# Second MoE matmul with full-row w2 pieces and a split-K partial, the gather buffers moved onto xT, and the expert schedule retimed

A Trainium2 kernel in raw Bass for eight cores, reviewed for correctness before it was run.

## The reference

~~~python
import numpy as np
import jax
import jax.numpy as jnp
def _softmax(x, axis=-1):
    return jax.nn.softmax(x, axis=axis)
def _gelu(x):
    return jax.nn.gelu(x, approximate=True)
def _silu(x):
    return jax.nn.silu(x)
def _sigmoid(x):
    return jax.nn.sigmoid(x)
def _layernorm(x, axis=-1, eps=1e-5):
    m = jnp.mean(x, axis=axis, keepdims=True)
    v = jnp.var(x, axis=axis, keepdims=True)
    return (x - m) / jnp.sqrt(v + eps)
def _scatter_add(tgt, idx, src, axis=0):
    return tgt.at[idx].add(src)
def _segment_sum(src, seg, n):
    return jax.ops.segment_sum(src, seg, n)
kernel_name = 'mk_prb_d1_jaxref_1024_1d85bb'
def setup_inputs(seed: int = 0):
    np.random.seed(seed)
    _w = jnp.asarray
    def _L0_attn_setup():
        import jax, jax.numpy as jnp
        import numpy as np
        B, T, DM, H, D = (2, 4096, 1024, 16, 64)
        HD = H * D
        PHASE_SCALE = 10.0
        def _multiscale_phasors(num_heads, head_dim):
            d = np.arange(head_dim, dtype=np.float32) / head_dim
            base = 10000.0 ** (-d)
            head_scale = 2.0 ** (-np.arange(num_heads, dtype=np.float32))
            return jnp.asarray(2.0 * np.pi * head_scale[:, None] * base[None, :], dtype=jnp.float32)
        def _holo_fused_step(v, binder, probe):
            mem = jnp.cumsum(v * binder, axis=1)
            t = v.shape[1]
            scale = jnp.sqrt(jnp.arange(1, t + 1, dtype=jnp.float32))[None, :, None, None]
            return jnp.real(mem * probe) / scale
        key = jax.random.key(seed)
        k0, k1, k2, k3 = jax.random.split(key, 4)
        x = jax.random.normal(k0, (B, T, DM), jnp.float32)
        Wk = jax.random.normal(k1, (DM, HD), jnp.float32) / np.float32(np.sqrt(DM))
        Wv = jax.random.normal(k2, (DM, HD), jnp.float32) / np.float32(np.sqrt(DM))
        Wo = jax.random.normal(k3, (HD, DM), jnp.float32) / np.float32(np.sqrt(HD))
        gate = jnp.full((H, 2), 0.5, jnp.float32)
        freqs = _multiscale_phasors(H, D)
        return {'x': x, 'Wk': Wk, 'Wv': Wv, 'Wo': Wo, 'gate': gate, 'freqs': freqs}
    _L0_attn_in = _L0_attn_setup()
    def _L0_ffn_setup():
        import jax, jax.numpy as jnp
        import numpy as np
        NUM_EXPERTS = 8
        N_EMBD = 1024
        D_FF = 4 * N_EMBD
        B, S = (4, 2048)
        key = jax.random.key(seed)
        ks = jax.random.split(key, 6)
        x = jax.random.normal(ks[0], (B, S, N_EMBD), dtype=jnp.float32)
        gate_w = jax.random.normal(ks[1], (N_EMBD, NUM_EXPERTS), dtype=jnp.float32) * 0.02
        w1 = jax.random.normal(ks[2], (NUM_EXPERTS, N_EMBD, D_FF), dtype=jnp.float32) * 0.02
        b1 = jnp.zeros((NUM_EXPERTS, D_FF), dtype=jnp.float32)
        w2 = jax.random.normal(ks[3], (NUM_EXPERTS, D_FF, N_EMBD), dtype=jnp.float32) * 0.02
        b2 = jnp.zeros((NUM_EXPERTS, N_EMBD), dtype=jnp.float32)
        return {'x': x, 'gate_w': gate_w, 'w1': w1, 'b1': b1, 'w2': w2, 'b2': b2}
    _L0_ffn_in = _L0_ffn_setup()
    _d = {
        "L0_attn_x": _L0_attn_in["x"],
        "L0_attn_Wk": _L0_attn_in["Wk"],
        "L0_attn_Wv": _L0_attn_in["Wv"],
        "L0_attn_Wo": _L0_attn_in["Wo"],
        "L0_attn_gate": _L0_attn_in["gate"],
        "L0_attn_freqs": _L0_attn_in["freqs"],
        "L0_ffn_gate_w": _L0_ffn_in["gate_w"],
        "L0_ffn_w1": _L0_ffn_in["w1"],
        "L0_ffn_b1": _L0_ffn_in["b1"],
        "L0_ffn_w2": _L0_ffn_in["w2"],
        "L0_ffn_b2": _L0_ffn_in["b2"],
    }
    _x0 = _d["L0_attn_x"]
    _d["L0_attn_x"] = jax.random.normal(jax.random.fold_in(jax.random.key(seed), 1), (4, 4096, 1024), dtype=_x0.dtype)
    del _x0
    return _d
def reference(L0_attn_x, L0_attn_Wk, L0_attn_Wv, L0_attn_Wo, L0_attn_gate, L0_attn_freqs, L0_ffn_gate_w, L0_ffn_w1, L0_ffn_b1, L0_ffn_w2, L0_ffn_b2):
    def _L0_attn_ref(x, Wk, Wv, Wo, gate, freqs):
        import jax, jax.numpy as jnp
        import numpy as np
        B, T, DM, H, D = (2, 4096, 1024, 16, 64)
        HD = H * D
        PHASE_SCALE = 10.0
        def _multiscale_phasors(num_heads, head_dim):
            d = np.arange(head_dim, dtype=np.float32) / head_dim
            base = 10000.0 ** (-d)
            head_scale = 2.0 ** (-np.arange(num_heads, dtype=np.float32))
            return jnp.asarray(2.0 * np.pi * head_scale[:, None] * base[None, :], dtype=jnp.float32)
        def _holo_fused_step(v, binder, probe):
            mem = jnp.cumsum(v * binder, axis=1)
            t = v.shape[1]
            scale = jnp.sqrt(jnp.arange(1, t + 1, dtype=jnp.float32))[None, :, None, None]
            return jnp.real(mem * probe) / scale
        Bb, Tt, _ = x.shape
        k_real = (x @ Wk).reshape(Bb, Tt, H, D)
        v = (x @ Wv).reshape(Bb, Tt, H, D).astype(jnp.complex64)
        k = jnp.exp(1j * (k_real * PHASE_SCALE))
        t = jnp.arange(Tt, dtype=jnp.float32)
        rotors = jnp.exp(1j * (t[:, None, None] * freqs))[None]
        out_pos = _holo_fused_step(v, rotors, jnp.conj(rotors))
        k_shifted = jnp.roll(k, 1, axis=1).at[:, 0].set(0.0)
        out_assoc = _holo_fused_step(v, jnp.conj(k_shifted), k)
        g_pos = gate[:, 0][None, None, :, None]
        g_assoc = gate[:, 1][None, None, :, None]
        out = out_pos * g_pos + out_assoc * g_assoc
        return out.reshape(Bb, Tt, HD) @ Wo
    def _L0_ffn_ref(x, gate_w, w1, b1, w2, b2):
        import jax, jax.numpy as jnp
        import numpy as np
        NUM_EXPERTS = 8
        N_EMBD = 1024
        D_FF = 4 * N_EMBD
        B, S = (4, 2048)
        Bb, Ss, D = x.shape
        x_flat = x.reshape(-1, D)
        router_logits = x_flat @ gate_w
        router_probs = jax.nn.softmax(router_logits, axis=-1)
        expert_idx = jnp.argmax(router_probs, axis=-1)
        expert_w = jnp.take_along_axis(router_probs, expert_idx[:, None], axis=1)[:, 0]
        out = jnp.zeros_like(x_flat)
        for e in range(NUM_EXPERTS):
            h = jax.nn.gelu(x_flat @ w1[e] + b1[e], approximate=False)
            y = h @ w2[e] + b2[e]
            sel = expert_idx == e
            out = out + jnp.where(sel, expert_w, 0.0)[:, None] * y
        return out.reshape(Bb, Ss, D)
    x = L0_attn_x
    xn = _layernorm(x, axis=-1)
    x = x + _L0_attn_ref(xn, L0_attn_Wk, L0_attn_Wv, L0_attn_Wo, L0_attn_gate, L0_attn_freqs) + _L0_ffn_ref(xn, L0_ffn_gate_w, L0_ffn_w1, L0_ffn_b1, L0_ffn_w2, L0_ffn_b2)
    return x
~~~

## The kernel before

This version passed the check below.

Parts that the change does not touch are left out, as marked.

~~~python
import contextlib
import numpy as np
import ml_dtypes
import concourse.bass as bass
import concourse.mybir as mybir
from concourse.bass_utils import run_bass_kernel_spmd
F32 = mybir.dt.float32
BF16 = mybir.dt.bfloat16
I32 = mybir.dt.int32
AF = mybir.ActivationFunctionType
ALU = mybir.AluOpType
AX = mybir.AxisListType
P = 128
KT = 8
DM = KT * P
NCT = 32
DFF = NCT * P
NE = 8
NLT = 16
TOWN = NLT * P
RT = 96
CAP = 3 * RT
XROWS = NE * CAP
LAST = (NE - 1) * CAP
CH = 512
LR = 256
NRING = 6
NCS = 3
NRES = 13
NYG = 4
MAGIC = 12582912.0
INV_2PI = 0.15915493667125702
C1 = 6.28125
C2 = 0.0019353071795864769
PI_LO = 3.1415925025939941
PI_HALF = 1.5707963267948966
PSC = 10.0 * INV_2PI
TURN = 6.283184
class Line:
    def __init__(self, sem):
        self.sem, self.n, self.q = sem, 0, []
    def op(self, fn, *toks):
        self.n += 1
        self.q.append((toks, fn, self.sem, 1))
        return (self.sem, self.n)
    def quiet(self, fn, *toks):
        self.q.append((toks, fn, None, 0))
    def dma(self, slot, fn, *toks):
        slot.n += 16
        self.q.append((toks, fn, slot.sem, 16))
        return (slot.sem, slot.n)
    def run(self, eng):
        seen = {}
        for toks, fn, sem, step in self.q:
            for tok in toks:
                if tok is not None and seen.get(id(tok[0]), 0) < tok[1]:
                    seen[id(tok[0])] = tok[1]
                    eng.wait_ge(tok[0], tok[1])
            ins = fn(eng)
            if sem is not None:
                ins.then_inc(sem, step)
class Slot:
    def __init__(self, sem):
        self.sem, self.n = sem, 0
    def tok(self):
        return (self.sem, self.n)
def build_program():
    nc = bass.Bass("TRN2", target_bir_lowering=False)
    ein = lambda nm, shp, dt=F32: nc.dram_tensor(nm, shp, dt, kind="ExternalInput")
# ... lines 70 to 73 left out
    wo = ein("wo", [DM, DM])
    w1 = ein("w1", [NE, DM, DFF])
    w2 = ein("w2", [NE, DFF, DM])
    cf_d = ein("cf", [P, 640])
    cb_d = ein("cb", [P, 384], BF16)
    tau_d = ein("tau", [1, LR])
    io_d = ein("io", [1, CAP])
    out_d = nc.dram_tensor("out", [TOWN, DM], F32, kind="ExternalOutput")
    xr_d = nc.dram_tensor("xr", [TOWN, DM], BF16)
    y_d = nc.dram_tensor("ys", [1 + LAST, DM], BF16)
    ym_d = nc.dram_tensor("ym", [1 + XROWS, DM], BF16)
    wt_d = nc.dram_tensor("wt", [TOWN, 1], F32)
    es = contextlib.ExitStack()
    at = [16512]
    def sb(nm, cols, dt=F32, off=None):
        size = cols * (4 if dt in (F32, I32) else 2)
        if off is None:
            off = at[0]
            at[0] += (size + 31) // 32 * 32
        return nc.alloc_sbuf_tensor_at(nm, [P, cols], dt, offset=off), off
    wks, final_off = sb("wks", KT * DM, BF16)
    wvs, _ = sb("wvs", KT * DM, BF16)
    rot, _ = sb("rot", KT * 2 * LR)
    cs = []
    cs_off = at[0]
    for k in range(NCS):
        cs.append(sb("cs%d" % k, 2 * (CH + 1))[0])
    vb = [sb("vb%d" % k, CH, BF16)[0] for k in range(NCS)]
    xT, _ = sb("xT", KT * CH, BF16)
    wos = sb("wos", KT * DM, BF16, final_off)[0]
    assert at[0] - final_off >= 2 * KT * DM + 4096 * NRES
    resf = [sb("resf%d" % i, DM, F32, final_off + 2 * KT * DM + 4096 * i)[0]
            for i in range(NRES)]
    ring = []
    ring_off = at[0]
    for k in range(NRING):
        ring.append(sb("ring%d" % k, 8 * CH, BF16)[0])
    hT, hT_off = sb("hT", NCT * CAP, BF16)
    xn32 = sb("xn32", KT * CH, F32, hT_off)[0]
    xsT, xsT_off = sb("xsT", KT * CAP, BF16)
    yT, yT_off = sb("yT", KT * CAP, BF16)
    iot = sb("iot", CAP, F32, yT_off)[0]
    xsr, xsr_off = sb("xsr", 3 * DM, BF16)
    yr = xsr
    xnb = [sb("xnb%d" % k, DM, BF16, xsr_off + 2048 * k)[0] for k in range(3)]
    pp, pp_off = sb("pp", 4 * CH)
    pth = sb("pth", KT * LR, F32, pp_off)[0]
    pn = sb("pn", KT * LR, F32, cs_off)[0]
    lgT = sb("lgT", CH, F32, cs_off + 4 * KT * LR)[0]
    r1 = at[0]
    z = [sb("z%d" % k, KT * CH, BF16)[0] for k in range(4)]
    yg = [sb("yg%d" % k, DM, BF16)[0] for k in range(NYG)]
    fxn = yg[2:]
    poh = [sb("poh%d" % i, CAP, BF16, r1 + 24576 + 2 * CAP * i)[0] for i in range(NLT)]
    assert 2 * CAP * NLT <= 8192 + 4096
    xt = [sb("xt%d" % k, DM, F32, r1 + 4096 * k)[0] for k in range(4)]
    xnf = [sb("xnf%d" % k, DM, F32, r1 + 16384 + 4096 * k)[0] for k in range(2)]
    stg = sb("stg", KT * CH, BF16, r1 + 24576)[0]
    cf, _ = sb("cfs", 640)
    cb, _ = sb("cbs", 384, BF16)
    gws = cf[:, 576:640]
    tau, tau_off = sb("tau_s", LR)
    one, _ = sb("one", 8)
    st, _ = sb("st", 2 * 12)
    mv, _ = sb("mv", 2 * 4)
    al, _ = sb("al", KT * 8)
    cpos, _ = sb("cpos", KT * 2)
    cas, _ = sb("cas", KT * 2)
    bnd, _ = sb("bnd", KT * 2)
    m2, _ = sb("m2", 4)
    m4, _ = sb("m4", 2)
    ra, rb, rc, rm = [sb("r%s" % c, NLT * NE, F32, xsT_off + 512 * k)[0]
                      for k, c in enumerate("abcm")]
    ohb, inc, car = [sb("r%s" % c, NLT * NE, BF16, xsT_off + 2048 + 256 * k)[0]
                     for k, c in enumerate("oic")]
    ohp, _ = sb("ohp", NLT * 2 * NE, BF16)
    rd4, _ = sb("rd4", 64)
# ... lines 151 to 163 left out
    zrow, _ = sb("zrow", 64, BF16)
    assert at[0] <= nc.sbuf_usable_end, at[0]
    ident = cf[:, 0:128]
    FC, GP, GA, RS, BM, PC, TR, TI, DESC, EC = 128, 136, 144, 152, 168, 169, 170, 176, 192, 200
    B1, B2 = 208, 464
    identb = cb[:, 0:128]
    trib = cb[:, 128:256]
    onesb = cb[:, 256:384]
    ps = lambda nm: es.enter_context(nc.psum_tensor(nm, [P, CH], F32))
    yb = [ps("yb%d" % k) for k in range(4)]
    wb = [ps("wb%d" % k) for k in range(4)]
    bank_free = [()] * 4
# ... lines 176 to 180 left out
    sem = lambda nm: es.enter_context(nc.semaphore(nm))
    T, V, S = Line(sem("t")), Line(sem("v")), Line(sem("s"))
    Y, G = Line(sem("y")), Line(sem("g"))
# ... lines 184 to 187 left out
    d_rw = [slot("rw%d" % k) for k in range(2)]
    d_io, d_wkv, d_wo, d_xs, d_ys = [slot(n) for n in ("io", "wkv", "wo", "xs", "ys")]
    d_ring = [slot("ring%d" % k) for k in range(NRING)]
    d_rf = [slot("rf%d" % k) for k in range(NRES)]
    d_out = [slot("out%d" % k) for k in range(NRES)]
    d_yg = [slot("yg%d" % k) for k in range(NYG)]
    d_z, d_wt, d_w7, d_og, d_fin = [slot(n) for n in ("z", "wt", "w7", "og", "fin")]
    def ap(t, off, dims):
        return bass.AP(t, off, dims)
    t_set = Y.dma(d_set, lambda e: e.dma_start(cf[:], cf_d[:, :]))
    t_set = Y.dma(d_set, lambda e: e.dma_start(cb[:], cb_d[:, :]))
    t_set = Y.dma(d_set, lambda e: e.dma_start(
        tau[:], ap(tau_d, 0, [[0, P], [1, LR]])))
    for k, val in enumerate((MAGIC, PI_HALF, 0.0, 1e-5)):
        V.op(lambda e, k=k, val=val: e.memset(one[:, k:k + 1], val))
    V.op(lambda e: e.memset(cpos[:], 0.0))
# ... lines 204 to 209 left out
    c_magic, c_half, c_zero = one[:, 0:1], one[:, 1:2], one[:, 2:3]
    for t_ in (y_d, ym_d):
        Y.dma(d_z, lambda e, t_=t_: e.dma_start(
            ap(t_, 0, [[64, 16], [1, 64]]), zrow[0:16, :]), t_ini)
    def load_iota(*toks):
        return Y.dma(d_io, lambda e: e.dma_start(
            iot[:], ap(io_d, 0, [[0, P], [1, CAP]])), *toks)
    rv3 = lambda half: ap(rot, half * LR, [[KT * 2 * LR, P], [2 * LR, KT], [1, LR]])
    t_r = [None]
    def rotor(j0, n):
# ... lines 220 to 226 left out
        t = V.op(lambda e: e.tensor_scalar(
            pn[:, q], pth[:, q], INV_2PI, MAGIC, ALU.mult, ALU.add), t)
        t = V.op(lambda e: e.tensor_scalar(pn[:, q], pn[:, q], MAGIC, None, ALU.subtract), t)
        t = V.op(lambda e: e.scalar_tensor_tensor(
            r, w3_(pn), -C1, w3_(pth), ALU.mult, ALU.add), t)
        t = V.op(lambda e: e.scalar_tensor_tensor(r, w3_(pn), -C2, r, ALU.mult, ALU.add), t)
        t_r[0] = V.op(lambda e: e.tensor_scalar(r, r, PI_LO, -PI_LO, ALU.min, ALU.max), t)
    col = lambda a: al[:, a * KT:(a + 1) * KT]
    t = V.op(lambda e: e.tensor_scalar(col(0), cf[:, FC:FC + KT], float(LR), None, ALU.mult), t_set)
    t = V.op(lambda e: e.tensor_scalar(col(1), col(0), INV_2PI, MAGIC, ALU.mult, ALU.add), t)
    t = V.op(lambda e: e.tensor_scalar(col(1), col(1), MAGIC, None, ALU.subtract), t)
    t = V.op(lambda e: e.scalar_tensor_tensor(col(2), col(1), -C1, col(0), ALU.mult, ALU.add), t)
    t = V.op(lambda e: e.scalar_tensor_tensor(col(2), col(1), -C2, col(2), ALU.mult, ALU.add), t)
    t_a = V.op(lambda e: e.tensor_scalar(col(2), col(2), PI_LO, -PI_LO, ALU.min, ALU.max), t)
    t_al2 = [None]
    def rotor_sines():
        t1 = S.op(lambda e: e.activation(rv3(0), rv3(1), AF.Abs), t_r[0])
        t2 = S.op(lambda e: e.activation(col(3), col(2), AF.Abs), t_a)
        S.op(lambda e: e.activation(rv3(0), rv3(0), AF.Sin, bias=c_half, scale=-1.0), t1, t_ini)
        S.op(lambda e: e.activation(rv3(1), rv3(1), AF.Sin))
        S.op(lambda e: e.activation(col(4), col(3), AF.Sin, bias=c_half, scale=-1.0), t2)
        t_al = S.op(lambda e: e.activation(col(5), col(2), AF.Sin))
        t_al2[0] = V.op(lambda e: e.tensor_scalar(col(6), col(5), -1.0, None, ALU.mult), t_al)
        carry_t[0] = t_al2[0]
    carry_t = [None]
    ca = lambda j: al[:, 4 * KT + j:4 * KT + j + 1]
    sa = lambda j: al[:, 5 * KT + j:5 * KT + j + 1]
    nsa = lambda j: al[:, 6 * KT + j:6 * KT + j + 1]
    w3 = lambda t_: ap(t_, 0, [[KT * DM, P], [DM, KT], [1, DM]])
    wsrc = lambda t_: ap(t_, 0, [[DM, P], [DM * P, KT], [1, DM]])
    pieces = []
    for e_ in range(NE):
        for q in range(8):
            pieces.append((ap(w1, e_ * DM * DFF + (q % 2) * 4 * P * DFF + (q // 2) * DM,
                              [[DFF, P], [DFF * P, 4], [1, DM]]), 4, DM))
        for h in range(2):
            for q in range(4):
                pieces.append((ap(w2, e_ * DFF * DM + q * KT * P * DM + h * CH,
                                  [[DM, P], [DM * P, KT], [1, CH]]), KT, CH))
    ring_tok = {}
    ring_at = [0]
    def feed(*toks):
        n = ring_at[0]
        if n >= len(pieces):
            return
        ring_at[0] += 1
        k = n % NRING
        src, a, b = pieces[n]
        ring_tok[n] = G.dma(d_ring[k], lambda e: e.dma_start(
            ap(ring[k], 0, [[8 * CH, P], [b, a], [1, b]]), src), *toks)
    x_at = [0]
    xt_free = [None] * 4
    st_free = [None] * 2
    nf_free = [()] * 2
    fx_free = [None] * 2
    x_order = [(xown, i) for i in range(NLT)] + [(xfh, i) for i in range(NLT)]
    loaded = []
    def pull():
        k = x_at[0]
        if k < len(x_order):
            x_at[0] += 1
            s4 = k % 4
            src, row = x_order[k][0], x_order[k][1] * P
            loaded.append((k, Y.dma(
                d_xt[s4], lambda e: e.dma_start(xt[s4][:], src[row:row + P, :]), xt_free[s4])))
    def stats(k, t_x):
# ... lines 293 to 297 left out
    def rstd(k, t):
        m = 4 * (k % 2)
        t = S.op(lambda e: e.activation(mv[:, m + 3:m + 4], mv[:, m + 1:m + 2], AF.Ln,
                                        bias=one[:, 3:4]), t, t_ini)
        return S.op(lambda e: e.activation(mv[:, m + 2:m + 3], mv[:, m + 3:m + 4], AF.Exp,
                                           scale=-0.5), t)
# ... lines 304 to 311 left out
    def rows_own(i, t_nf):
        k3 = i % 3
        t_b = S.op(lambda e: e.activation(xnb[k3][:], xnf[i % 2][:], AF.Identity),
                   t_nf, xr_free[k3])
        xr_free[k3] = Y.dma(d_xr[k3], lambda e: e.dma_start(
            xr_d[i * P:(i + 1) * P, :], xnb[k3][:]), t_b)
        return t_b
    def turn_own(i, t_nf):
        s2 = i % 2
        got = []
        for h in range(2):
            kb, b, free = bank()
            for a in range(4):
# ... lines 325 to 327 left out
                if a < 3:
                    T.quiet(f, t_nf, t_set, *free)
                else:
                    t_tr = T.op(f)
            got.append((kb, b, t_tr))
        return got
    def put_own(i, got):
        ev = []
        for h, (kb, b, t_tr) in enumerate(got):
            dst = ap(xn32, 4 * h * CH + (i % 4) * P, [[KT * CH, P], [CH, 4], [1, P]])
            t_f = S.op(lambda e, d=dst, b=b: e.activation(
                d, ap(b, 0, [[CH, P], [P, 4], [1, P]]), AF.Identity), t_tr, xn32_free[0])
            bank_free[kb] = (t_f,)
            ev.append(t_f)
        return ev
    xn32_free, lgT_free, lgT_done = [None], [None], [None]
    lgp = lambda i: (yb[0], i * NE) if i < 12 else (yb[1], (i - 12) * NE)
    def logits(i0, n, ev):
        b = yb[3]
        c = slice((i0 % 4) * P, (i0 % 4 + n) * P)
        for kt in range(KT):
# ... lines 349 to 352 left out
            if kt < KT - 1:
                T.quiet(f, *ev, lgT_done[0])
            else:
                t_l = T.op(f)
        if i0 + n in (4, 8, 12):
            xn32_free[0] = t_l
        t_c = S.op(lambda e: e.activation(lgT[0:NE, c], b[0:NE, c], AF.Identity),
                   t_l, lgT_free[0])
        lgT_done[0] = t_c
# ... lines 362 to 369 left out
    def row8(t_, off, n):
        return ap(t_, off, [[64, P], [1, n], [0, NE]])
    def slots(cols, first, t, below=XROWS):
        n = cols.stop - cols.start
        q = lambda k: rd4[:, k * n:(k + 1) * n]
# ... lines 375 to 388 left out
    def lines_up(i, t):
# ... lines 390 to 394 left out
        return t_m
    def take_lists(t_m):
        part = lambda o: ap(acc, o, [[CH, RT], [2 * NE, 3], [1, NE]])
        h3 = ap(idh, 0, [[3 * NE, RT], [NE, 3], [1, NE]])
# ... lines 399 to 515 left out
    CW = CH + 1
# ... lines 517 to 572 left out
    def sums(s):
        j, sl = s % 8, s % NCS
        t = edge(s)
        def dot(o, n, x, y, to, tok):
            return V.op(lambda e: e.scalar_tensor_tensor(
                pp[:, o:o + n], x, 1.0, y, ALU.mult, ALU.mult, accum_out=to), tok)
# ... lines 579 to 592 left out
        t_e = assoc(1)
        t_e = V.op(lambda e: e.tensor_tensor(
            cas[:, 2 * j:2 * j + 2], cas[:, 2 * j:2 * j + 2], m4[:], ALU.add), t_e)
        carry_t[0] = t_e
        body_t[s] = t_e
        if s == 31:
            for c_ in (cpos, cas, bnd):
                carry_t[0] = V.op(lambda e, c_=c_: e.tensor_scalar(
                    c_[:], c_[:], cf[:, BM:BM + 1], None, ALU.mult), carry_t[0], t_e)
        yield
    def outs(s):
        c, j, sl = s // 8 - 4, s % 8, s % NCS
        t = edge(s)
        W = 4 * CH
# ... lines 607 to 612 left out
        probe = ap(cs[sl], 1, [[2 * CW, P], [CW, 2], [1, CH]])
        def scan(off, n, init, tok):
            q = pp[:, off:off + n]
            return V.op(lambda e: e.tensor_tensor_scan(
                q, q, ap(one, 2, [[8, P], [0, n]]), init, ALU.add, ALU.add), tok)
        V.op(lambda e: e.tensor_tensor(
            ap(pp, 0, [[W, P], [CH, 2], [LR, 2], [1, LR]]), v4,
# ... lines 620 to 638 left out
        q2 = lambda off: ap(pp, off, [[W, P], [CH, 2], [1, LR]])
        t1 = V.op(lambda e: e.tensor_tensor(q2(0), q2(0), q2(LR), ALU.add), t1)
        t2 = V.op(lambda e: e.tensor_tensor(
            pp[:, 2 * CH:3 * CH], pp[:, 2 * CH:3 * CH], pp[:, 3 * CH:4 * CH], ALU.add), t2)
        z_t[(c, j)] = V.op(lambda e: e.tensor_tensor(
            ap(z[c], j * CH, [[KT * CH, P], [LR, 2], [1, LR]]), q2(0),
            ap(pp, 2 * CH, [[W, P], [LR, 2], [1, LR]]), ALU.add), t2)
        yield
    def body(s):
        return sums(s) if s < 32 else outs(s)
    def unit(s):
        if s >= 1:
            sins(s - 1)
        t_u = kv(s) if s < 64 else None
        parts = body(s - 1) if s >= 1 else iter((0, 0))
        next(parts)
        if s < 64:
            rneg(s, t_u)
        next(parts)
    t_wo = [None]
    rf_t, out_t, yg_t = {}, {}, {}
    def load_wo():
        t_wo[0] = G.dma(d_wo, lambda e: e.dma_start(w3(wos), wsrc(wo)), *buf_free[0])
    def load_x(i):
        k = i % NRES
        if i < NLT:
            rf_t[i] = Y.dma(d_rf[k], lambda e: e.dma_start(
                resf[k][:], xown[i * P:(i + 1) * P, :]), body_t[63], out_t.get(i - NRES))
    def wo_part(i, h):
        c, tt, k = i // 4, i % 4, i % NRES
        kb, b, free = bank()
        for j in range(KT):
            fn = lambda e, j=j: e.matmul(
                b[:], z[c][:, j * CH + tt * P:j * CH + (tt + 1) * P],
                wos[:, j * DM + h * CH:j * DM + (h + 1) * CH],
                start=(j == 0), stop=(j == KT - 1))
            if j < KT - 1:
                T.quiet(fn, t_wo[0], z_t[(c, j)], *free)
            else:
                t_m = T.op(fn, z_t[(c, j)])
        q = resf[k][:, h * CH:(h + 1) * CH]
        t_a = V.op(lambda e: e.scalar_tensor_tensor(
            q, b[:], cf[:, RS + i:RS + i + 1], q, ALU.mult, ALU.add), t_m, rf_t[i])
        bank_free[kb] = (t_a,)
        if h == 1:
            rf_t[i] = t_a
            load_x(i + 4)
            fetch_rows(i + 2, y_d)
            if i > 0:
                add_rows(i - 1)
            if i == NLT - 1:
                add_rows(i)
    def fetch_rows(i, rows):
        if i < NLT:
            g = i % NYG
            yr_at[i] = G.dma(d_yg[g], lambda e: e.indirect_dma_start(
                out=yg[g][:], out_offset=None, in_=rows[:, :],
                in_offset=bass.IndirectOffsetOnAxis(ap=gidx[:, i:i + 1], axis=0)),
                d_ys.tok(), d_z.tok(), t_gi[0], yg_t.get(i - NYG), *fx_free)
    yr_at = {}
    def add_rows(i):
        k, g = i % NRES, i % NYG
        yg_t[i] = V.op(lambda e: e.scalar_tensor_tensor(
            resf[k][:], yg[g][:], wtok[:, i:i + 1], resf[k][:], ALU.mult, ALU.add),
            yr_at[i], rf_t[i])
        out_t[i] = Y.dma(d_out[k], lambda e: e.dma_start(
            out_d[i * P:(i + 1) * P, :], resf[k][:]), yg_t[i])
    t_gi = [None]
    xs_t = {}
    xsr_free = [()]
    xsT_free = [None]
    def load_xs(e_):
        for a in range(3):
            xs_t[e_] = G.dma(d_xs, lambda e, a=a: e.indirect_dma_start(
                out=xsr[0:RT, a * DM:(a + 1) * DM], out_offset=None, in_=xr_d[:, :],
                in_offset=bass.IndirectOffsetOnAxis(
                    ap=idx[0:RT, a * NE + e_:a * NE + e_ + 1], axis=0)),
                t_idx[0], *[d.tok() for d in d_xr], *xsr_free[0])
    xsT_t = {}
    def turn_xs(e_):
        for k0 in range(0, KT, 3):
# ... lines 720 to 722 left out
            for kt in ks:
                for a in range(3):
                    fn = lambda e, kt=kt, a=a, bb=bb, k0=k0: e.transpose(
                        bb[:, (kt - k0) * CAP + a * RT:(kt - k0) * CAP + (a + 1) * RT],
                        xsr[0:RT, a * DM + kt * P:a * DM + (kt + 1) * P], cb[0:RT, 0:RT])
                    if kt == ks[-1] and a == 2:
                        t_m = T.op(fn)
                    else:
                        T.quiet(fn, xs_t[e_], *free)
            m = len(ks)
            t_s = S.op(lambda e, k0=k0, m=m, bb=bb: e.activation(
                xsT[:, k0 * CAP:(k0 + m) * CAP], bb[:, 0:m * CAP], AF.Identity),
                t_m, xsT_free[0])
            bank_free[kb] = (t_s,)
        xsr_free[0] = (t_m,)
        xsT_t[e_] = t_s
    hT_free = [None]
    h_t = {}
    yb_free = [None] * 4
    yT_t = {}
    yr_t = {}
    def stage1(e_, at_ct):
        for q in range(4):
            n = e_ * 16 + 2 * q
            for a in range(8):
                ct = 8 * q + a
                kb, b, free = bank()
                for kt in range(KT):
                    k = (n + kt // 4) % NRING
                    fn = lambda e, kt=kt, b=b, a=a, k=k: e.matmul(
                        b[:, 0:CAP],
                        ring[k][:, (kt % 4) * DM + a * P:(kt % 4) * DM + (a + 1) * P],
                        xsT[:, kt * CAP:(kt + 1) * CAP], start=(kt == 0), stop=(kt == KT - 1))
                    if a == 7 and kt == 3:
                        t_half = T.op(fn)
                    elif kt < KT - 1:
                        T.quiet(fn, ring_tok[n + kt // 4], xsT_t[e_], *free)
                    else:
                        t_m = T.op(fn, ring_tok[n + 1])
                h_t[ct] = S.op(lambda e, b=b, ct=ct: e.activation(
                    hT[:, ct * CAP:(ct + 1) * CAP], b[:, 0:CAP], AF.Gelu,
                    bias=cf[:, B1 + e_ * NCT + ct:B1 + e_ * NCT + ct + 1]), t_m, hT_free[0])
                bank_free[kb] = (h_t[ct],)
                if ct == NCT - 1:
                    xsT_free[0] = t_m
                if a == 7:
                    feed(t_half)
                    feed(t_m)
                for fn in at_ct.get(ct, ()):
                    fn()
    def y_rows(e_, h):
        for a in range(3):
            kb, b, free = bank()
            bb = b[:].bitcast(BF16)
            for d in range(4):
                fn = lambda e, d=d, a=a, bb=bb: e.transpose(
                    bb[0:RT, d * P:(d + 1) * P],
                    yT[:, (4 * h + d) * CAP + a * RT:(4 * h + d) * CAP + (a + 1) * RT], identb)
                if d < 3:
                    T.quiet(fn, yT_t[h], *free)
                else:
                    t_m = T.op(fn)
            t_s = S.op(lambda e, bb=bb, a=a: e.activation(
                yr[0:RT, a * DM + h * CH:a * DM + (h + 1) * CH], bb[0:RT, 0:CH], AF.Identity),
                t_m, *xsr_free[0])
            bank_free[kb] = (t_s,)
            yr_t[h] = t_s
        yTr_t[h] = t_m
    yTr_t = {}
    def store_y(e_, to):
        Y.dma(d_ys, lambda e: e.dma_start(
            ap(to, (1 + e_ * CAP) * DM, [[DM, RT], [RT * DM, 3], [1, DM]]),
            ap(yr, 0, [[3 * DM, RT], [DM, 3], [1, DM]])), yr_t[0], yr_t[1])
        xsr_free[0] = (d_ys.tok(),)
    def stage2(e_, at_kc):
        for h in range(2):
            for kc in range(NCT):
                n = e_ * 16 + 8 + h * 4 + kc // 8
                k = n % NRING
                for d in range(4):
                    fn = lambda e, d=d, kc=kc, k=k: e.matmul(
                        yb[d][:, 0:CAP],
                        ring[k][:, (kc % 8) * CH + d * P:(kc % 8) * CH + (d + 1) * P],
                        hT[:, kc * CAP:(kc + 1) * CAP], start=(kc == 0), stop=(kc == NCT - 1))
                    if kc == NCT - 1 or (d == 3 and kc % 8 == 7):
                        t_m = T.op(fn, ring_tok[n], h_t[kc])
                        if kc == NCT - 1:
                            yd_t[d] = t_m
                    else:
                        T.quiet(fn, ring_tok[n], h_t[kc], yb_free[d] if kc == 0 else None)
                if kc % 8 == 7:
                    feed(t_m)
                if kc == NCT - 1:
                    for d in range(4):
                        m = 4 * h + d
                        yT_t[h] = S.op(lambda e, d=d, m=m: e.activation(
                            yT[:, m * CAP:(m + 1) * CAP], yb[d][:, 0:CAP], AF.Identity,
                            bias=cf[:, B2 + e_ * KT + m:B2 + e_ * KT + m + 1]),
                            yd_t[d], yTr_t.get(h))
                        yb_free[d] = yT_t[h]
                for fn in at_kc.get(h * NCT + kc, ()):
                    fn()
        hT_free[0] = t_m
    yd_t = {}
    og_t = [None, None]
    def weights_last():
        kb, b, free = bank()
        t = T.op(lambda e: e.transpose(b[0:NLT, 0:P], wtok[:], ident), t_gi[0], *free)
        t = S.op(lambda e: e.activation(wtT[0:NLT, :], b[0:NLT, 0:P], AF.Identity), t)
        bank_free[kb] = (t,)
        t = Y.dma(d_wt, lambda e: e.dma_start(ap(wt_d, 0, [[P, NLT], [1, P]]), wtT[0:NLT, :]), t)
        for a in range(3):
            og_t[0] = G.dma(d_w7, lambda e, a=a: e.indirect_dma_start(
                out=w7[0:RT, a:a + 1], out_offset=None, in_=wt_d[:, :],
                in_offset=bass.IndirectOffsetOnAxis(
                    ap=idx[0:RT, a * NE + NE - 1:a * NE + NE], axis=0)), t)
    def fetch_last():
        for a in range(3):
            og_t[1] = G.dma(d_og, lambda e, a=a: e.indirect_dma_start(
                out=resf[a][0:RT, :], out_offset=None, in_=out_d[:, :],
                in_offset=bass.IndirectOffsetOnAxis(
                    ap=idx[0:RT, a * NE + NE - 1:a * NE + NE], axis=0)),
                *[d.tok() for d in d_out])
    def last_rows(h):
        for a in range(3):
            kb, b, free = bank()
            bb = b[:].bitcast(BF16)
            for d in range(4):
                fn = lambda e, d=d, a=a, bb=bb: e.transpose(
                    bb[0:RT, d * P:(d + 1) * P],
                    yT[:, (4 * h + d) * CAP + a * RT:(4 * h + d) * CAP + (a + 1) * RT], identb)
                if d < 3:
                    T.quiet(fn, yT_t[h], *free)
                else:
                    t_m = T.op(fn)
            q = resf[a][0:RT, h * CH:(h + 1) * CH]
            t_v = V.op(lambda e, a=a, bb=bb, q=q: e.scalar_tensor_tensor(
                q, bb[0:RT, 0:CH], w7[0:RT, a:a + 1], q, ALU.mult, ALU.add), t_m, *og_t)
            bank_free[kb] = (t_v,)
            if h == 1:
                G.dma(d_fin, lambda e, a=a: e.indirect_dma_start(
                    out=out_d[:, :], out_offset=bass.IndirectOffsetOnAxis(
                        ap=idl[0:RT, a:a + 1], axis=0),
                    in_=resf[a][0:RT, :], in_offset=None,
                    bounds_check=TOWN - 1, oob_is_err=False), t_v)
    for _ in range(4):
        pull()
    t_io[0] = load_iota()
    st_t = {}
    def begin(n):
        if n < NLT:
            k, t_x = loaded.pop(0)
            st_t[n] = (k, stats(k, t_x))
    def end(n):
        if n < NLT:
            st_t[n] = (st_t[n][0], rstd(*st_t[n]))
    begin(0)
    end(0)
    evs, turning = {}, None
    groups = {3: (0, 4), 7: (4, 4), 11: (8, 4), 14: (12, 3), 15: (15, 1)}
# ... lines 883 to 885 left out
    for i in range(NLT):
# ... lines 887 to 892 left out
        nf_free[i % 2] = (t_b, got[1][2])
        end(i + 1)
        if turning:
            turn_logits(*turning)
            turning = None
        if i - 1 in groups and i < NLT - 1:
            turning = group(i - 1)
        evs[i] = put_own(i, got)
# ... lines 901 to 918 left out
    for i in range(12, NLT):
        t_m = lines_up(i, t_pos[i])
    take_lists(t_m)
    load_xs(0)
    turn_rows(0)
    turn_rows(1)
    fh_norm(2, 3)
    weigh()
    xsT_free[0] = t_gi[0]
    yb_free[:] = [t_gi[0]] * 4
    for _ in range(NRING - 4):
        feed()
# ... lines 931 to 934 left out
    U = lambda s: lambda: unit(s)
    L = lambda i, *nxt: lambda: (turn_rows(i), fh_norm(*nxt) if nxt else None)
    O = lambda i: lambda: own_turn(i)
    W = lambda a, b: [lambda i=i, h=h: wo_part(i, h) for i in range(a, b) for h in range(2)]
    US = lambda a, b: [U(s) for s in range(a, b)]
    OS = lambda c: [O(4 * c + a) for a in range(4)]
    mix = lambda a, b: [x for p in zip(a, b) for x in p]
    two = lambda: (load_rows(0), load_rows(1))
    load_x4 = lambda: [load_x(i) for i in range(4)]
    first = {
        0: mix(US(0, 4), [L(4), L(5, 6, 7), L(6), L(7, 8, 9)]),
        1: US(12, 16) + [L(12), U(16), L(13, 14, 15), U(17)],
# ... lines 947 to 954 left out
        0: US(4, 8) + [L(8), L(9, 10, 11), U(8), L(10), U(9), L(11, 12, 13), U(10), U(11)],
        1: [L(14), U(18), L(15), U(19), two, weights_last] + US(20, 24),
        2: US(28, 34),
        3: US(38, 40) + OS(1) + US(40, 41),
        4: US(45, 48) + OS(2) + US(48, 49),
        5: US(53, 56) + OS(3) + US(56, 57),
        6: US(61, 64) + [load_wo, U(64), load_x4],
        7: W(8, 16),
    }
    def spread(items, n, fixed=()):
        out = {}
        for k, x in fixed:
            out.setdefault(k, []).append(x)
        for k, x in enumerate(items):
            out.setdefault((2 * k + 1) * n // (2 * len(items)), []).append(x)
        return out
    for e_ in range(NE):
        fix = []
        if e_ > 0:
            fix.append((2, lambda e_=e_: (y_rows(e_ - 1, 1), store_y(e_ - 1, y_d))))
        if e_ == NE - 1:
            fix.append((2, lambda: (fetch_rows(0, y_d), fetch_rows(1, y_d))))
        else:
            fix.append((9, lambda e_=e_: load_xs(e_ + 1)))
        stage1(e_, spread(first[e_], NCT, fix))
        if e_ + 1 < NE:
            fix = [(NCT + 5, lambda e_=e_: y_rows(e_, 0)),
                   (20, lambda e_=e_: turn_xs(e_ + 1))]
            stage2(e_, spread(second[e_], 2 * NCT, fix))
        else:
            stage2(e_, spread(second[e_], NCT, [(NCT + 6, fetch_last),
                                                    (NCT + 20, lambda: last_rows(0))]))
    last_rows(1)
    def more():
        bank_free[:] = [()] * 4
        yb_free[:] = [None] * 4
        for x in (h_t, yT_t, yr_t, yTr_t, ring_tok, rf_t, out_t, yg_t):
            x.clear()
        ring_at[0] = 0
        xsr_free[0] = ()
        t_idx[0], fx_free[:] = None, [None] * 2
        all_ = slice(0, NLT)
        t = V.op(lambda e: e.tensor_scalar(base[:], base[:], float(CAP), None, ALU.add))
        t_gi[0] = slots(all_, base[:, 0:1], t)
        t_i = load_iota()
        for i in range(NLT):
            t_m = lines_up(i, mark(i, rd4[:, i:i + 1], t_gi[0], t_i))
        take_lists(t_m)
        xsT_free[0], hT_free[0] = t_idx[0], t_m
        yb_free[:] = [t_idx[0]] * 4
        def load_out(i):
            rf_t[i] = Y.dma(d_rf[i % NRES], lambda e: e.dma_start(
                resf[i % NRES][:], out_d[i * P:(i + 1) * P, :]), out_t.get(i - NRES))
        for i in range(NRES):
            load_out(i)
        for _ in range(NRING):
            feed()
        for e_ in range(NE):
            load_xs(e_)
            turn_xs(e_)
            stage1(e_, {})
            stage2(e_, {NCT + 5: [lambda e_=e_: y_rows(e_, 0)]})
            y_rows(e_, 1)
            store_y(e_, ym_d)
        for i in range(NLT):
            fetch_rows(i, ym_d)
            add_rows(i)
            if i + NRES < NLT:
                load_out(i + NRES)
    lines = [T, V, S, Y, G]
    all_slots = ([d_set, d_io, d_wkv, d_wo, d_xs, d_ys, d_z, d_wt, d_w7, d_og, d_fin]
                 + d_xt + d_xr + d_rw + d_ring + d_rf + d_out + d_yg)
    def flush():
        done = [d.tok() for d in d_out + [d_fin] if d.n]
        with nc.Block() as block:
            @block.tensor
            def _(e):
                T.run(e)
            @block.vector
            def _(e):
                V.run(e)
# ... lines 1036 to 1039 left out
            def _(e):
                G.run(e)
                for tok in done:
                    e.wait_ge(*tok)
            @block.sync
            def _(e):
                Y.run(e)
                for tok in done:
                    e.wait_ge(*tok)
    def rewind():
        nc.all_engine_barrier()
# ... lines 1051 to 1056 left out
    with es:
        flush()
        over = nc.values_load(flag[0:1, 0:1])
        with nc.If(over > 0):
            rewind()
            nc.vector.memset(base[:], 0.0)
            with nc.Fori(1, (TOWN + CAP - 1) // CAP):
                nc.all_engine_barrier()
                for x in lines:
# ... lines 1066 to 1071 left out
_NC_CACHE = {}
def _get_nc():
    if "full" not in _NC_CACHE:
        _NC_CACHE["full"] = build_program()
    return _NC_CACHE["full"]
def host_inputs(core, x_full, Wk, Wv, Wo, gate, freqs, gate_w, w1, b1, w2, b2):
    b, half = core // 2, core % 2
    f32 = np.float32
# ... lines 1080 to 1093 left out
    cf[:, 192:200] = np.arange(NE, 0, -1, dtype=f32)[None, :]
    cf[:, 200:208] = 1 + CAP * np.arange(NE, dtype=f32)[None, :]
    cf[:, 208:464] = col(b1.reshape(-1))
    cf[:, 464:528] = col(b2.reshape(-1))
# ... lines 1098 to 1102 left out
    return {
        "xown": np.ascontiguousarray(x_full[b, own0:own0 + TOWN]),
        "xfh": np.ascontiguousarray(x_full[b, 0:TOWN]),
        "wk": Wk, "wv": Wv, "wo": Wo, "w1": w1, "w2": w2,
        "cf": cf, "cb": cb.astype(ml_dtypes.bfloat16),
        "tau": np.arange(LR, dtype=f32)[None, :],
        "io": np.arange(CAP, dtype=f32)[None, :],
    }
def kernel(L0_attn_x, L0_attn_Wk, L0_attn_Wv, L0_attn_Wo, L0_attn_gate,
# ... lines 1112 to 1127 left out
~~~

## The change

The change streams w2 in contiguous 1024-wide rows instead of 512-wide column halves, so each ring piece serves both output halves. To fit six ring buffers, `stage2` runs four phases, (u,h) = (0,0), (0,1), (1,1), (1,0). The first phase is parked in an fp32 `ypart` and the last phase adds it back. The freed xT space holds four of six `yg` gather buffers, residual buffers drop to 11, `add_rows` lags by two tiles, and the `y_rows`/`store_y` hooks move to suit the new finishing order.

~~~diff
--- before.py
+++ after.py
@@ -25,10 +25,10 @@
 CH = 512
 LR = 256
 NRING = 6
 NCS = 3
-NRES = 13
-NYG = 4
+NRES = 11
+NYG = 6
 MAGIC = 12582912.0
 INV_2PI = 0.15915493667125702
 C1 = 6.28125
 C2 = 0.0019353071795864769
@@ -98,11 +98,11 @@
     cs_off = at[0]
     for k in range(NCS):
         cs.append(sb("cs%d" % k, 2 * (CH + 1))[0])
     vb = [sb("vb%d" % k, CH, BF16)[0] for k in range(NCS)]
-    xT, _ = sb("xT", KT * CH, BF16)
+    xT, xT_off = sb("xT", KT * CH, BF16)
     wos = sb("wos", KT * DM, BF16, final_off)[0]
-    assert at[0] - final_off >= 2 * KT * DM + 4096 * NRES
+    assert xT_off - final_off >= 2 * KT * DM + 4096 * NRES
     resf = [sb("resf%d" % i, DM, F32, final_off + 2 * KT * DM + 4096 * i)[0]
             for i in range(NRES)]
     ring = []
     ring_off = at[0]
@@ -121,10 +121,11 @@
     pn = sb("pn", KT * LR, F32, cs_off)[0]
     lgT = sb("lgT", CH, F32, cs_off + 4 * KT * LR)[0]
     r1 = at[0]
     z = [sb("z%d" % k, KT * CH, BF16)[0] for k in range(4)]
-    yg = [sb("yg%d" % k, DM, BF16)[0] for k in range(NYG)]
-    fxn = yg[2:]
+    ypart, _ = sb("ypart", 4 * CAP)
+    fxn = [sb("fxn%d" % k, DM, BF16)[0] for k in range(2)]
+    yg = [sb("yg%d" % k, DM, BF16, xT_off + 2048 * k)[0] for k in range(NYG - 2)] + fxn
     poh = [sb("poh%d" % i, CAP, BF16, r1 + 24576 + 2 * CAP * i)[0] for i in range(NLT)]
     assert 2 * CAP * NLT <= 8192 + 4096
     xt = [sb("xt%d" % k, DM, F32, r1 + 4096 * k)[0] for k in range(4)]
     xnf = [sb("xnf%d" % k, DM, F32, r1 + 16384 + 4096 * k)[0] for k in range(2)]
@@ -258,12 +259,11 @@
     for e_ in range(NE):
         for q in range(8):
             pieces.append((ap(w1, e_ * DM * DFF + (q % 2) * 4 * P * DFF + (q // 2) * DM,
                               [[DFF, P], [DFF * P, 4], [1, DM]]), 4, DM))
-        for h in range(2):
-            for q in range(4):
-                pieces.append((ap(w2, e_ * DFF * DM + q * KT * P * DM + h * CH,
-                                  [[DM, P], [DM * P, KT], [1, CH]]), KT, CH))
+        for q in range(8):
+            pieces.append((ap(w2, e_ * DFF * DM + q * 4 * P * DM,
+                              [[DM, P], [DM * P, 4], [1, DM]]), 4, DM))
     ring_tok = {}
     ring_at = [0]
     def feed(*toks):
         n = ring_at[0]
@@ -683,19 +683,21 @@
         if h == 1:
             rf_t[i] = t_a
             load_x(i + 4)
             fetch_rows(i + 2, y_d)
-            if i > 0:
+            if i > 1:
+                add_rows(i - 2)
+            if i == NLT - 1:
                 add_rows(i - 1)
-            if i == NLT - 1:
                 add_rows(i)
     def fetch_rows(i, rows):
         if i < NLT:
             g = i % NYG
             yr_at[i] = G.dma(d_yg[g], lambda e: e.indirect_dma_start(
                 out=yg[g][:], out_offset=None, in_=rows[:, :],
                 in_offset=bass.IndirectOffsetOnAxis(ap=gidx[:, i:i + 1], axis=0)),
-                d_ys.tok(), d_z.tok(), t_gi[0], yg_t.get(i - NYG), *fx_free)
+                d_ys.tok(), d_z.tok(), t_gi[0], yg_t.get(i - NYG), *fx_free,
+                *buf_free[0])
     yr_at = {}
     def add_rows(i):
         k, g = i % NRES, i % NYG
         yg_t[i] = V.op(lambda e: e.scalar_tensor_tensor(
@@ -793,36 +795,52 @@
         Y.dma(d_ys, lambda e: e.dma_start(
             ap(to, (1 + e_ * CAP) * DM, [[DM, RT], [RT * DM, 3], [1, DM]]),
             ap(yr, 0, [[3 * DM, RT], [DM, 3], [1, DM]])), yr_t[0], yr_t[1])
         xsr_free[0] = (d_ys.tok(),)
+    part_t = [None]
     def stage2(e_, at_kc):
-        for h in range(2):
-            for kc in range(NCT):
-                n = e_ * 16 + 8 + h * 4 + kc // 8
+        for s, (u, h) in enumerate(((0, 0), (0, 1), (1, 1), (1, 0))):
+            for c in range(NCT // 2):
+                kc = u * (NCT // 2) + c
+                n = e_ * 16 + 8 + kc // 4
                 k = n % NRING
+                first, end = c == 0 and s != 2, c == NCT // 2 - 1 and s != 1
+                used = s in (1, 3) and kc % 4 == 3
                 for d in range(4):
-                    fn = lambda e, d=d, kc=kc, k=k: e.matmul(
+                    fn = lambda e, d=d, kc=kc, k=k, h=h, first=first, end=end: e.matmul(
                         yb[d][:, 0:CAP],
-                        ring[k][:, (kc % 8) * CH + d * P:(kc % 8) * CH + (d + 1) * P],
-                        hT[:, kc * CAP:(kc + 1) * CAP], start=(kc == 0), stop=(kc == NCT - 1))
-                    if kc == NCT - 1 or (d == 3 and kc % 8 == 7):
+                        ring[k][:, (kc % 4) * DM + (4 * h + d) * P:
+                                (kc % 4) * DM + (4 * h + d + 1) * P],
+                        hT[:, kc * CAP:(kc + 1) * CAP], start=first, stop=end)
+                    if end or (d == 3 and used):
                         t_m = T.op(fn, ring_tok[n], h_t[kc])
-                        if kc == NCT - 1:
-                            yd_t[d] = t_m
+                        yd_t[d] = t_m
                     else:
-                        T.quiet(fn, ring_tok[n], h_t[kc], yb_free[d] if kc == 0 else None)
-                if kc % 8 == 7:
+                        T.quiet(fn, ring_tok[n], h_t[kc], yb_free[d] if first else None)
+                if used:
                     feed(t_m)
-                if kc == NCT - 1:
+                if end:
                     for d in range(4):
                         m = 4 * h + d
-                        yT_t[h] = S.op(lambda e, d=d, m=m: e.activation(
-                            yT[:, m * CAP:(m + 1) * CAP], yb[d][:, 0:CAP], AF.Identity,
-                            bias=cf[:, B2 + e_ * KT + m:B2 + e_ * KT + m + 1]),
-                            yd_t[d], yTr_t.get(h))
-                        yb_free[d] = yT_t[h]
-                for fn in at_kc.get(h * NCT + kc, ()):
+                        part = ypart[:, d * CAP:(d + 1) * CAP]
+                        to = yT[:, m * CAP:(m + 1) * CAP]
+                        if s < 3:
+                            t_e = S.op(lambda e, d=d, m=m, to=(to if s else part): e.activation(
+                                to, yb[d][:, 0:CAP], AF.Identity,
+                                bias=cf[:, B2 + e_ * KT + m:B2 + e_ * KT + m + 1]),
+                                yd_t[d], yTr_t.get(h) if s else part_t[0])
+                        else:
+                            t_e = V.op(lambda e, d=d, to=to, part=part: e.tensor_tensor(
+                                to, yb[d][:, 0:CAP], part, ALU.add),
+                                yd_t[d], yTr_t.get(h), part_in)
+                        yb_free[d] = t_e
+                    if s == 0:
+                        part_in = t_e
+                    else:
+                        yT_t[h] = t_e
+                for fn in at_kc.get(s * (NCT // 2) + c, ()):
                     fn()
+        part_t[0] = t_e
         hT_free[0] = t_m
     yd_t = {}
     og_t = [None, None]
     def weights_last():
@@ -858,9 +876,9 @@
             q = resf[a][0:RT, h * CH:(h + 1) * CH]
             t_v = V.op(lambda e, a=a, bb=bb, q=q: e.scalar_tensor_tensor(
                 q, bb[0:RT, 0:CH], w7[0:RT, a:a + 1], q, ALU.mult, ALU.add), t_m, *og_t)
             bank_free[kb] = (t_v,)
-            if h == 1:
+            if h == 0:
                 G.dma(d_fin, lambda e, a=a: e.indirect_dma_start(
                     out=out_d[:, :], out_offset=bass.IndirectOffsetOnAxis(
                         ap=idl[0:RT, a:a + 1], axis=0),
                     in_=resf[a][0:RT, :], in_offset=None,
@@ -969,26 +987,28 @@
             out.setdefault((2 * k + 1) * n // (2 * len(items)), []).append(x)
         return out
     for e_ in range(NE):
         fix = []
+        at_y = 12 if e_ < NE - 1 else 5
         if e_ > 0:
-            fix.append((2, lambda e_=e_: (y_rows(e_ - 1, 1), store_y(e_ - 1, y_d))))
+            fix.append((at_y, lambda e_=e_: (y_rows(e_ - 1, 0), store_y(e_ - 1, y_d))))
         if e_ == NE - 1:
-            fix.append((2, lambda: (fetch_rows(0, y_d), fetch_rows(1, y_d))))
+            fix.append((at_y, lambda: (fetch_rows(0, y_d), fetch_rows(1, y_d))))
         else:
-            fix.append((9, lambda e_=e_: load_xs(e_ + 1)))
+            fix.append((at_y + 3, lambda e_=e_: load_xs(e_ + 1)))
         stage1(e_, spread(first[e_], NCT, fix))
         if e_ + 1 < NE:
-            fix = [(NCT + 5, lambda e_=e_: y_rows(e_, 0)),
+            fix = [(53, lambda e_=e_: y_rows(e_, 1)),
                    (20, lambda e_=e_: turn_xs(e_ + 1))]
             stage2(e_, spread(second[e_], 2 * NCT, fix))
         else:
             stage2(e_, spread(second[e_], NCT, [(NCT + 6, fetch_last),
-                                                    (NCT + 20, lambda: last_rows(0))]))
-    last_rows(1)
+                                                (54, lambda: last_rows(1))]))
+    last_rows(0)
     def more():
         bank_free[:] = [()] * 4
         yb_free[:] = [None] * 4
+        part_t[0] = None
         for x in (h_t, yT_t, yr_t, yTr_t, ring_tok, rf_t, out_t, yg_t):
             x.clear()
         ring_at[0] = 0
         xsr_free[0] = ()
@@ -1012,10 +1032,10 @@
         for e_ in range(NE):
             load_xs(e_)
             turn_xs(e_)
             stage1(e_, {})
-            stage2(e_, {NCT + 5: [lambda e_=e_: y_rows(e_, 0)]})
-            y_rows(e_, 1)
+            stage2(e_, {53: [lambda e_=e_: y_rows(e_, 1)]})
+            y_rows(e_, 0)
             store_y(e_, ym_d)
         for i in range(NLT):
             fetch_rows(i, ym_d)
             add_rows(i)
~~~

## The check

The check is the build for the chip, then a run in the instruction-level simulator with its race detector on. The run must end, and the outputs must be finite and agree with the reference within bounds. The ways it can end:

A. it passes
B. a data race: two accesses to the same memory (SBUF, PSUM or DRAM) that nothing orders, a PSUM bank conflict among them
C. a semaphore race: a wait that different increments can meet, or an increment or clear that is not ordered with a wait and can change what the wait sees
D. deadlock or hang: instructions wait on each other for ever, whether the build finds the cycle, the simulator stops, or the run times out
E. NaN or inf turns up in an output or on the way
F. wrong values: finite, but they differ from the reference by more than the check allows
G. a read of memory that was never written or still holds another tile's data, or an access out of bounds
H. the build refuses the kernel: no space, an operand or instruction that the hardware rules do not allow, or a check of the builder such as low-precision accumulation
I. the chip stops the program with an error

## The review, before the run

**SBUF layout.** `xT_off` is 81120 and `final_off` is 16512, so 64608 bytes are available. The assert needs 16384 + 11·4096 = 61440, and `resf` ends at 77952, below `vb`. The four `yg` buffers fill xT exactly (8192 bytes). `ypart` plus `fxn` take 8704 bytes against 8192 before. The hidden small tensors must absorb those 512 bytes, which looks possible. `poh` runs 1024 bytes into `ypart`, but its readers are PE ops that precede the first `ypart` write through `yd_t`.

**Ring.** Pieces 8–11 of an expert are released in phase 1 and pieces 12–15 in phase 3, both in piece order. Eight feeds in `stage1` load up to piece 13, and four in phase 1 reach piece 17. Every `ring_tok[n]` exists when it is used. Column index `(kc % 4) * DM + (4 * h + d) * P` matches the new w2 pattern.

**PSUM yb.** Phases 0 and 3 each start and stop. Phase 1 starts and phase 2 stops, so h=1 accumulates all 32 chunks. Each start waits on `yb_free[d]`, set by the previous evacuation. The final add has one PSUM input, and bias is applied once per half.

**ypart, yT, xsr.** The ACT write of `ypart` waits on `part_t[0]`, and the V read waits on `part_in`. yT writes wait on `yTr_t.get(h)`. `y_rows(e,1)` at step 53 follows its evacuation at step 47. `load_xs` follows `store_y` through `xsr_free`. `last_rows(1)` then `last_rows(0)`, with the scatter at h == 0, is consistent.

**resf and yg reuse.** `load_x(11)` is emitted in `wo_part(7,1)`, after `out_t[0]`. `fetch_rows(i+2)` needs `yg_t[i-4]`, which exists. `*buf_free[0]` also guards `wos` over `wks`, so it should be the last kv matmul, which frees xT.

**Overflow path.** `more()` resets `fx_free` and `part_t` but not visibly `buf_free`, which `fetch_rows` now waits on. If `rewind` clears the semaphores, that old T count may never be reached. This matters only if an expert exceeds 288 tokens on some core.

**y_d: least trusted.** `store_y(6, y_d)` must precede every gather from `y_d`. The gathers are ordered only by `d_ys.tok()`, read when `fetch_rows` is emitted.
- Before, the store sat at ct 2 of expert 7's `stage1`. Now `at_y = 12 if e_ < NE - 1 else 5` puts it at ct 5.
- `first[7]` is not shown. `second[7]` is `W(8, 16)`, so `first[7]` should be `W(0, 8)`, which is 16 items over 32 steps.
- `spread` puts item k at `(2 * k + 1) * n // (2 * len(items))` = 2k+1. `wo_part(0,0)` lands at ct 1 and `wo_part(0,1)` at ct 3.
- `wo_part(0,1)` runs `fetch_rows(i + 2, y_d)`, which is `fetch_rows(2, y_d)`, at ct 3.

At ct 3 only `store_y(0)` to `store_y(5)` have been emitted, so `d_ys.tok()` is 96 rather than 112. `y_rows(6,0)` and `store_y(6)` come two column tiles later. The G-queue gather for tile 2 therefore waits for the rows of experts 0 to 5 only.

`store_y(6)` on the Y queue waits on `yr_t[0], yr_t[1]`, and neither depends on the gather. `d_z`, `t_gi`, `fx_free` and `buf_free` are all older than the store. Nothing orders the read of expert 6's rows in `y_d` against their write. The Trainium skill's DMA page states that separate DMAs are ordered only by waiting on the completion semaphore.

Tile 2 has 128 tokens, about 16 of them for expert 6, so the row ranges really overlap. The gather probably runs first and takes never-written DRAM, which is NaN. `add_rows(2)` uses it only at ct 19, so the conflicting store comes before any NaN reaches the vector engine. Gathers 0 and 1 follow the store in the same hook list, and gather 3, at ct 7, is also later.

Chances: A 7%, B 70%, C 2%, D 5%, E 7%, F 2%, G 3%, H 4%, I 0%.
Forecast: B

## The result

The version produced NaN or inf.

~~~text
NonfiniteError: ys has 27648 nan elements, 21.09375% of the runs that the gather moves
~~~

## The repair

A later version passed the same check. Against the failing version:

~~~diff
--- before.py
+++ after.py
@@ -986,39 +986,43 @@
         for k, x in enumerate(items):
             out.setdefault((2 * k + 1) * n // (2 * len(items)), []).append(x)
         return out
     for e_ in range(NE):
         fix = []
         at_y = 12 if e_ < NE - 1 else 5
         if e_ > 0:
             fix.append((at_y, lambda e_=e_: (y_rows(e_ - 1, 0), store_y(e_ - 1, y_d))))
         if e_ == NE - 1:
-            fix.append((at_y, lambda: (fetch_rows(0, y_d), fetch_rows(1, y_d))))
+            fix.insert(0, (at_y, lambda: (fetch_rows(0, y_d), fetch_rows(1, y_d))))
         else:
             fix.append((at_y + 3, lambda e_=e_: load_xs(e_ + 1)))
-        stage1(e_, spread(first[e_], NCT, fix))
+        lead = 0 if e_ < NE - 1 else at_y + 1
+        plan = {lead + k: v for k, v in spread(first[e_], NCT - lead).items()}
+        for k, x in fix:
+            plan.setdefault(k, []).insert(0, x)
+        stage1(e_, plan)
         if e_ + 1 < NE:
             fix = [(53, lambda e_=e_: y_rows(e_, 1)),
                    (20, lambda e_=e_: turn_xs(e_ + 1))]
             stage2(e_, spread(second[e_], 2 * NCT, fix))
         else:
             stage2(e_, spread(second[e_], NCT, [(NCT + 6, fetch_last),
                                                 (54, lambda: last_rows(1))]))
     last_rows(0)
     def more():
         bank_free[:] = [()] * 4
         yb_free[:] = [None] * 4
         part_t[0] = None
         for x in (h_t, yT_t, yr_t, yTr_t, ring_tok, rf_t, out_t, yg_t):
             x.clear()
         ring_at[0] = 0
         xsr_free[0] = ()
-        t_idx[0], fx_free[:] = None, [None] * 2
+        t_idx[0], fx_free[:], buf_free[0] = None, [None] * 2, ()
         all_ = slice(0, NLT)
         t = V.op(lambda e: e.tensor_scalar(base[:], base[:], float(CAP), None, ALU.add))
         t_gi[0] = slots(all_, base[:, 0:1], t)
         t_i = load_iota()
         for i in range(NLT):
             t_m = lines_up(i, mark(i, rd4[:, i:i + 1], t_gi[0], t_i))
         take_lists(t_m)
         xsT_free[0], hT_free[0] = t_idx[0], t_m
         yb_free[:] = [t_idx[0]] * 4
~~~

## Which parts matter

Each of these was run through the same check:

- only the part of the repair at lines 995 to 998 (from `fix.append((at_y, lambda: (fetch_rows(0, y_d), fetch_rows(1, y_d))))`) of the failing version: passed the check
- only the part of the repair at lines 1015 to 1015 (from `t_idx[0], fx_free[:] = None, [None] * 2`) of the failing version: produced NaN or inf, as before

## Why

**The fault.** `fetch_rows` gathers rows of `y_d`, the DRAM tensor named "ys". It orders itself after the row stores through `d_ys.tok()`. That call returns the count reached when the hook is emitted, so it covers only stores already emitted.

The change moved expert 6's store to a later hook of expert 7's `stage1`. With `at_y = 12 if e_ < NE - 1 else 5`, the pair `y_rows(e_ - 1, 0), store_y(e_ - 1, y_d)` runs at column tile 5, where the store had run at 2. The call `spread(first[e_], NCT, fix)` did not move.

`second[7]` is `W(8, 16)`, so `first[7]`, whose line is left out, is taken to be `W(0, 8)`. Its 16 items over 32 steps fall at `(2 * k + 1) * n // (2 * len(items))` = 2k + 1:

- ct 1: `wo_part(0, 0)`.
- ct 3: `wo_part(0, 1)`, which calls `fetch_rows(i + 2, y_d)`, that is, tile 2.
- ct 5: expert 6's `y_rows` and `store_y`, then `fetch_rows(0, y_d)` and `fetch_rows(1, y_d)`.
- ct 7: `wo_part(1, 1)`, which fetches tile 3.

At ct 3 six stores have been emitted, so the token is 6 · 16 = 96. Covering expert 6 needs 112. The gather's other tokens (`d_z`, `t_gi[0]`, `fx_free`, `buf_free[0]`) are all older, and `yg_t.get(i - NYG)` is None.

The store still needs transposes that stand behind the matmuls of column tiles 0 to 5 in the tensor queue. The gather is therefore free to run first, and it reads rows of expert 6 that nothing has written.

**The message.** The simulator fills unwritten memory with NaN. 27648 elements are 27 rows of 1024, and 21.09375% is 27/128. One 128-row gather therefore found 27 unwritten rows, which fits one tile's tokens routed to expert 6. The message is about the gather's own read: it names no vector instruction, and the NaN rows show that the store had not yet written them.

In the earlier version the store was emitted at ct 2, one step before the tile 2 gather, and the token already read 112.

**The repair.** The part at lines 995 to 998 passes alone. For expert 7 it sets `lead` to `at_y + 1` = 6 and spreads the items over the remaining 26 steps. Item 0 lands at ct 6, and item 1, the one that fetches tile 2, at 6 + 78 // 32 = 8. Both come after the store at ct 5, so every gather's token is 112.

The new loop puts each fixed hook at the front of its list, which reverses hooks that share a step. `fix.insert(0, ...)` compensates, so the store still precedes fetches 0 and 1. For the other experts `lead` is 0 and the plan is as before. This is a cure: each gather now waits for the completion of all seven stores.

The line that adds `buf_free[0]` to the resets in `more()` has nothing to do with this failure. Alone it gave NaN as before, and the version without it passes. It concerns the overflow path, where `fetch_rows` would otherwise wait on an old token.

**Not settled.** The message names neither the tile, the expert nor the core. Tile 2 and expert 6 come from the count above, with `first[7]` inferred. No run shows whether the `more()` reset is needed.

## On a chip

Yes: the gather would wait for only 96 and could fetch whatever DRAM held in expert 6's rows, so the outputs of those tokens could be wrong or non-finite, and nothing in the kernel would report it. This rests on the code's tokens and on the rule of the Trainium skill's DMA page that a DMA reading what an earlier DMA writes must wait for that DMA's completion semaphore; no chip run is shown.

## The review in hindsight

The review named the cause exactly: `fetch_rows(2, y_d)` emitted at ct 3 with the token at 96, two steps before the store that raises it to 112. It chose B where the result was E.

The step that went wrong is "`add_rows(2)` uses it only at ct 19, so the conflicting store comes before any NaN reaches the vector engine." It assumed that NaN counts only once a compute instruction consumes it. The gather is itself a read of `y_d`, and the tool reported there, on the "runs that the gather moves".

The review had already written that the gather "probably runs first and takes never-written DRAM, which is NaN". The code supported that order. The store at ct 5 sits behind six column tiles of matmuls and the `y_rows` transposes, while the gather's tokens were all older. With the read first in time and its source unwritten, the NaN is met before there is a conflicting write to report. E deserved far more than 7%.

The suspicion about `buf_free` in `more()` matches a line of the repair, but the runs of the two parts show it did not cause this failure.

## What to carry to other kernels

When a wait token is read from a counter at the moment a hook is emitted, it covers only the producers emitted so far. Moving a producer's hook later therefore means recounting every consumer hook against its new step, including calls buried in other work items, such as a prefetch of tile i + 2. If an unordered read can reach never-written memory ahead of its write, the failure can surface as NaN at the read itself, even when that read is a DMA. Dividing the NaN count by the row length, or taking the percentage of the rows moved, shows how many rows were missing when whole rows are unwritten.
